# A change to a kernel

A Trainium2 kernel in raw Bass. Each change is traced through the code before it is run; then its result is given, and at the end why.

## The inputs

From the reference program:

~~~python
kernel_name = 'mk_gnn_ffn_d1_gnn_r8_9b589e'
~~~

The reference program's inputs, by name, type and shape:

~~~text
x: float32 [6250, 256]
src: int32 [200000]
dst: int32 [200000]
edge_attr_4: float32 [200000, 4]
edge_attr_8: float32 [200000, 8]
node_vec1: float32 [6250, 1]
L0_gnn_W_sc0: float32 [64, 64]
L0_gnn_W_sc1: float32 [64, 64]
L0_gnn_W_lin1_0: float32 [64, 64]
L0_gnn_W_lin1_1: float32 [64, 64]
L0_gnn_fc_w0: float32 [8, 64]
L0_gnn_fc_w1: float32 [64, 256]
L0_gnn_W_lin2_0: float32 [128, 64]
L0_gnn_W_lin2_1: float32 [128, 64]
L0_ffn_router_w: float32 [8, 256]
L0_ffn_w1: float32 [8, 256, 256]
L0_ffn_b1: float32 [8, 256]
L0_ffn_w2: float32 [8, 256, 256]
L0_ffn_b2: float32 [8, 256]
~~~

## The kernel

This version passes the check below. Parts that the changes do not touch are left out, as marked.

~~~python
from contextlib import ExitStack
import numpy as np
import concourse.bass as bass
from concourse import mybir
F32 = mybir.dt.float32
F32R = mybir.dt.float32r
I32 = mybir.dt.int32
U32 = mybir.dt.uint32
ALU = mybir.AluOpType
ACT = mybir.ActivationFunctionType
AX = mybir.AxisListType
P = 128
N, E = 6250, 200000
MUL, NB, RN = 64, 8, 64
D = 4 * MUL
Y = 2 * D
NT = -(-N // P)
SUBS, QS = 4, 4
WIN = QS * P
GROUP = SUBS * WIN
GT = SUBS * QS
NG = -(-E // GROUP)
BLK = 4
NBLK = -(-NG // BLK)
NGP = NBLK * BLK
EPAD = NGP * GROUP
RANKS = P // SUBS
NE, TOPK = 8, 2
CT = 2
CW = CT * P
NC = -(-NT // CT)
NTP = NC * CT
NPAD = NTP * P
STEP_NODES = CW // BLK
# ... lines 35 to 38 left out
C_S = float(np.float32(np.sin(np.pi / 8.0)))
C_X = float(np.float32(np.cos(np.pi / 8.0)))
INV_M = 1.0 / np.sqrt(MUL)
OUT_SCALE = float(C_X / np.sqrt(2 * MUL) / np.sqrt(16.0) / np.sqrt(RN))
INV_SQRT3 = float(1.0 / np.sqrt(3.0))
HID_SCALE = float(1.0 / np.sqrt(NB))
WINDOW_AT = [2 * (pos % 2) + pos // 2 for pos in range(SUBS)]
# ... lines 46 to 51 left out
DRIFT = 32
JLOW = -DRIFT
JCOLS = 64 + 2 * DRIFT
def since(eng, sem, value):
    if not isinstance(value, int) or value > 0:
        eng.wait_ge(sem, value)
def unrolled(step):
    for g in range(NG):
        step(g // 8, g % 8)
def by_groups(eng, step):
    for i in range(2):
        for s in range(8):
            step(i, s)
    with eng.Fori(2, NG // 8) as i:
        for s in range(8):
            step(i, s)
    for s in range(NG % 8):
        step(NG // 8, s)
class Chain:
    def __init__(self, eng, sem):
        self.eng, self.sem, self.count = eng, sem, 0
    def then(self, ins):
        self.count += 1
        ins.then_inc(self.sem, 1)
        self.eng.wait_ge(self.sem, self.count)
def gnn_moe(nc, x, z, zt, src, dst, dst_nat, firsts, bases, sh, e8, wlin, wsc, fc0, fc1, w_l20, w_l21,
            router_t, w1, b1, w2, b2, out):
    h_table = nc.dram_tensor("h_table", (NT * P, D), F32, kind="Internal").ap()
    xnT_d = nc.dram_tensor("xnT_d", (NC, P, CT, D), F32, kind="Internal").ap()
    y_sums = nc.dram_tensor("y_sums", (NPAD, Y), F32, kind="Internal").ap()
    with ExitStack() as whole:
        def sb(name, shape, dt=F32, ctx=whole):
            return ctx.enter_context(nc.sbuf_tensor(name, shape, dt))
        def semw(name):
            return whole.enter_context(nc.semaphore(name))
        zcol = sb("zcol", [P, NTP])
        ident = sb("ident", [P, P])
        ones = sb("ones", [P, P])
        eps_col = sb("eps_col", [P, 1])
        wl2 = sb("wl2", [P, 2, MUL])
        wsc_s = sb("wsc_s", [P, 2, P])
        router_s = sb("router_s", [P, 2, NE])
        b1_s = sb("b1_s", [P, NE, 2])
        b2_s = sb("b2_s", [NE, D])
        fc0_s = sb("fc0_s", [48, P])
        fc1_s = sb("fc1_s", [P, D])
        riota = sb("riota", [P, RANKS])
        jota = sb("jota", [P, JCOLS])
        eighth = sb("eighth", [P, NE])
        rank = sb("rank", [P, NG * GT])
        ncol = sb("ncol", [P, NG])
        flag = sb("flag", [1, 1], I32)
        src_s = [sb(f"src_s{k}", [P, BLK * GT], I32) for k in range(2)]
        sh_s = [sb(f"sh_s{k}", [P, BLK * GT, 4]) for k in range(2)]
        zrow = sb("zrow", [P, CW])
        e8_s = [sb(f"e8_s{v}", [48, WIN]) for v in range(2)]
        src_in = [semw(f"src_in{k}") for k in range(2)]
        sh_in = [semw(f"sh_in{k}") for k in range(2)]
        e8_in = [semw(f"e8_in{v}") for v in range(2)]
        moe_w_in = semw("moe_w_in")
        xnT_out = semw("xnT_out")
        XNT_STORES = 6
        zrow_in = semw("zrow_in")
        def load_src(sp, b, half):
            sp.dma_start(src_s[half][:, :], src[bass.ds(b, 1), :, :].rearrange("b p t -> (b p) t")).then_inc(src_in[half], 16)
        def load_sh(sp, b, half):
            sp.dma_start(sh_s[half][:, :, :].rearrange("p t c -> p (t c)"), sh[bass.ds(b, 1), :, :].rearrange("b p t -> (b p) t")).then_inc(sh_in[half], 16)
        def load_z(sp, c):
            sp.dma_start(zrow[:, :], z[:, bass.ds(c * CW, CW)].to_broadcast((P, CW))).then_inc(zrow_in, 16)
        def load_e8(sp, g, v):
            for h in range(2):
                sp.dma_start(e8_s[v][32 * h:32 * h + 2 * NB, :], e8[bass.ds(g, 1), h, :, :].rearrange("g f e -> (g f) e")).then_inc(e8_in[v], 16)
        with ExitStack() as cx, ExitStack() as c1:
            X_all = sb("X_all", [P, NT, D], ctx=cx)
            def s1(name, shape, dt=F32):
                return sb(name, shape, dt, c1)
            def sem(name):
                return c1.enter_context(nc.semaphore(name))
            LOADS = [(0, 3), (3, 7), (7, 14), (14, 21), (21, 28), (28, 35), (35, 42), (42, 49)]
            PAIRS = NC
            st = s1("st", [P, NT, 6])
            mv = s1("mv", [P, NT, 2])
            rz = s1("rz", [P, NT])
            std = s1("std", [P, NT])
            wlin_s = s1("wlin_s", [P, 2, P])
            xn = [s1(f"xn{u}", [P, CT, D]) for u in range(3)]
# ... lines 138 to 146 stand in the diff
            ncol_i = s1("ncol_i", [P, NG], I32)
            nodes = s1("nodes", [P, 1])
            off = s1("off", [P, NG])
            bad = s1("bad", [P, 8])
            tps = [c1.enter_context(nc.psum_tensor(f"tps{u}", [P, CT, D], F32)) for u in range(2)]
            lin_ps = [c1.enter_context(nc.psum_tensor(f"lin_ps{u}", [P, CT, D], F32)) for u in range(2)]
# ... lines 153 to 159 stand in the diff
                sem("xn_ready"), sem("tr_ready"), sem("xnT_ready"), sem("lin_ready"), sem("h_ready"))
            h_out = [sem(f"h_out{u}") for u in range(4)]
            bad_ready, bad_ps = sem("bad_ready"), sem("bad_ps")
            def pair_tiles(p):
                return min(CT, NT - CT * p)
            def load_of(t):
                return next(c for c, (a, b) in enumerate(LOADS) if a <= t < b)
            with nc.Block() as block:
                @block.sync
# ... lines 169 to 184 stand in the diff
                                load_sh(sp, k, k)
                                load_e8(sp, k, k)
                            load_z(sp, 0)
                    for u in range(4):
                        sp.wait_ge(h_out[u], 16 * len(range(u, PAIRS, 4)))
                @block.gpsimd
                def _(pool):
                    xt = x.rearrange("(t p) d -> p t d", p=P)
                    for c, (a, b) in enumerate(LOADS[:3]):
                        pool.dma_start(X_all[:, a:b, :], xt[:, a:b, :]).then_inc(x_in[c], 16)
                    chain = Chain(pool, pool_step)
                    chain.then(pool.memset(ident[:, :], 0.0))
                    pool.memset(ones[:, :], 1.0)
                    chain.then(pool.affine_select(out=ident[:, :], in_=ident[:, :], compare_op=ALU.not_equal, fill=1.0,
                                                  base=0, pattern=[[-1, P]], channel_multiplier=1))
                    pool.sem_inc(pool_const, 1)
                    for c, (a, b) in enumerate(LOADS):
                        if c >= 3:
                            pool.dma_start(X_all[:, a:b, :], xt[:, a:b, :]).then_inc(x_in[c], 16)
                    chain.then(pool.iota(riota[:, :], [[1, RANKS]], base=0, channel_multiplier=0, allow_small_or_imprecise_dtypes=True))
                    chain.then(pool.iota(jota[:, :], [[1, JCOLS]], base=JLOW, channel_multiplier=0, allow_small_or_imprecise_dtypes=True))
                    chain.then(pool.iota(eighth[:, :], [[-1, NE]], base=NE, channel_multiplier=0, allow_small_or_imprecise_dtypes=True))
                    chain.then(pool.iota(nodes[:, :], [[1, 1]], base=0, channel_multiplier=STEP_NODES, allow_small_or_imprecise_dtypes=True))
# ... lines 208 to 242 stand in the diff
                    act.dma_start(wlin_s[:, :, :], wlin).then_inc(w_in, 16)
                    act.dma_start(wsc_s[:, :, :], wsc).then_inc(wl_in, 16)
                    act.dma_start(wl2[:, 0, :], w_l20).then_inc(wl_in, 16)
                    for h in range(2):
                        act.dma_start(wl2[(1 - h) * MUL:(2 - h) * MUL, 1, :], w_l21[h * MUL:(h + 1) * MUL, :]).then_inc(wl_in, 16)
                    act.wait_ge(w_in, 16)
                    act.mul(wlin_s[:, :, :], wlin_s[:, :, :], float(INV_M)).then_inc(w_scaled, 1)
                    act.wait_ge(const_ready, 1)
                    def deviation(c):
                        a, b = LOADS[c]
                        act.wait_ge(var_ready, c + 1)
                        act.activation(std[:, a:b], mv[:, a:b, 1], ACT.Sqrt, bias=eps_col[:, 0:1]).then_inc(std_ready, 1)
                    def h_of(p):
                        u, n = p % 4, pair_tiles(p)
                        act.wait_ge(lin_ready, p + 1)
                        since(act, h_out[u], 16 * (p // 4))
                        act.copy(hrow[u][:, 0:n, :], lin_ps[p % 2][:, 0:n, :]).then_inc(h_ready, 1)
                    deviation(0)
                    done = 1
                    for p in range(PAIRS):
                        n = pair_tiles(p)
                        while done < len(LOADS) and done <= load_of(CT * p + n - 1) + 1:
                            deviation(done)
                            done += 1
                        act.wait_ge(tr_ready, p + 1)
                        act.copy(X_all[:, CT * p:CT * p + n, :], tps[p % 2][:, 0:n, :]).then_inc(xnT_ready, 1)
                        if p > 0:
                            h_of(p - 1)
                        if p == 6:
                            act.dma_start(router_s[:, :, :], router_t).then_inc(wl_in, 16)
                            act.dma_start(b1_s[:, :, :], b1).then_inc(wl_in, 16)
                            act.dma_start(b2_s[:, :], b2).then_inc(wl_in, 16)
                            for h in range(2):
                                act.dma_start(fc0_s[32 * h:32 * h + 2 * NB, :], fc0).then_inc(wl_in, 16)
                            for h in range(2):
                                act.dma_start(fc1_s[h * RN:(h + 1) * RN, :], fc1).then_inc(wl_in, 16)
                        if p == 14:
                            act.wait_ge(wl_in, 16 * 11)
                            act.mul(wsc_s[:, :, :], wsc_s[:, :, :], float(INV_M * C_S))
                            act.mul(wl2[0:MUL, 0, :], wl2[0:MUL, 0, :], OUT_SCALE)
                            act.mul(wl2[MUL:P, 0, :], wl2[MUL:P, 0, :], OUT_SCALE * INV_SQRT3)
                            act.mul(wl2[:, 1, :], wl2[:, 1, :], OUT_SCALE)
                    h_of(PAIRS - 1)
                @block.tensor
                def _(pe):
                    pe.wait_ge(pool_const, 1)
                    pe.wait_ge(w_scaled, 1)
                    def lin(p):
                        pe.wait_ge(xnT_ready, p + 1)
                        since(pe, h_ready, p - 1)
                        for t in range(pair_tiles(p)):
                            for b in range(2):
                                last = pe.matmul(lin_ps[p % 2][:, t, b * P:(b + 1) * P], X_all[:, CT * p + t, b * P:(b + 1) * P], wlin_s[:, b, :], start=True, stop=True)
                        last.then_inc(lin_ready, 1)
                    for p in range(PAIRS):
                        pe.wait_ge(xn_ready, p + 1)
                        since(pe, xnT_ready, p - 1)
                        for t in range(pair_tiles(p)):
                            for b in range(2):
                                last = pe.transpose(tps[p % 2][:, t, b * P:(b + 1) * P], xn[p % 3][:, t, b * P:(b + 1) * P], ident[:, :])
                        last.then_inc(tr_ready, 1)
                        if p > 0:
                            lin(p - 1)
                        if p == PAIRS // 2:
                            pe.wait_ge(bad_ready, 1)
                            pe.matmul(flag_ps[0:1, 0:1], bad[:, 4:5], ones[:, 0:1], start=True, stop=True).then_inc(bad_ps, 1)
                    lin(PAIRS - 1)
                @block.vector
                def _(dve):
                    chain = Chain(dve, dve_step)
                    dve.memset(eps_col[:, :], EPS).then_inc(const_ready, 1)
                    def stats(c):
                        dve.wait_ge(x_in[c], 16)
                        for t in range(*LOADS[c]):
                            last = dve.bn_stats(st[:, t, :], X_all[:, t, :])
                        last.then_inc(bn_done, 1)
                        dve.wait_ge(bn_done, c + 1)
# ... lines 320 to 325 stand in the diff
                        if c + 1 < len(LOADS):
                            stats(c + 1)
                        dve.wait_ge(std_ready, c + 1)
                        chain.then(dve.reciprocal(rz[:, a:b], std[:, a:b]))
                        chain.then(dve.tensor_tensor(rz[:, a:b], rz[:, a:b], zcol[:, a:b], ALU.mult))
                        for t in range(a, b):
                            p = t // CT
                            if t % CT == 0:
                                since(dve, tr_ready, p - 2)
# ... lines 335 to 340 stand in the diff
            def s2(name, shape, dt=F32):
                return sb(name, shape, dt, c2)
            def sem(name):
                return c2.enter_context(nc.semaphore(name))
            w1_hi = s2("w1_hi", [P, NE, 2, D], F32R)
            w1_lo = s2("w1_lo", [P, NE, 2, D], F32R)
            w2_s = s2("w2_s", [P, NE, 2, D])
            xnT = s2("xnT", [P, CT, D])
            hid = [s2(f"hid{v}", [P, 2, WIN]) for v in range(2)]
            xs = [s2(f"xs{v}", [P, QS, SUBS, D]) for v in range(2)]
            mid = [s2(f"mid{q}", [P, SUBS, Y]) for q in range(QS)]
            eq = s2("eq", [P, GT, RANKS])
            sel = [s2(f"sel{v}", [P, GT, 4, RANKS]) for v in range(2)]
            part = [s2(f"part{k}", [P, Y]) for k in range(8)]
            S = s2("S", [P, S_COLS])
            yT = s2("yT", [P, 4, CW])
            X = [s2(f"X{k}", [P, CT, D]) for k in range(2)]
            X_last = s2("X_last", [P, 1, D])
            tn = s2("tn", [P, CT, D])
            tnT = s2("tnT", [P, 2, CW])
            t_hi = [s2(f"t_hi{k}", [P, 2, CW], F32R) for k in range(2)]
            t_lo = [s2(f"t_lo{k}", [P, 2, CW], F32R) for k in range(2)]
            g_s = [s2(f"g_s{k}", [P, 2, CW]) for k in range(2)]
            st2 = s2("st2", [P, CT, 6])
            mv2 = s2("mv2", [P, CT, 2])
            std2 = s2("std2", [P, CT])
            rstd2 = s2("rstd2", [P, CT])
            rest, prob = s2("rest", [P, CT, NE]), s2("prob", [P, CT, NE])
            pick = [s2(f"pick{n}", [P, CT, NE]) for n in range(2)]
            top = [s2(f"top{n}", [P, CT]) for n in range(3)]
            comb = [s2(f"comb{k}", [P, CT, NE]) for k in range(2)]
            combT = s2("combT", [NE, CW])
            before = s2("before", [P, P])
            dcol_i = s2("dcol_i", [P, 1], I32)
            dcol = s2("dcol", [P, 1])
            first = s2("first", [P, 2])
            row_s = [s2(f"row_s{k}", [P, 1], U32) for k in range(2)]
            w_ps = [c2.enter_context(nc.psum_tensor(f"w_ps{k}", [P, 2, 2, D], F32)) for k in range(2)]
            y_ps = c2.enter_context(nc.psum_tensor("y_ps", [P, Y], F32))
            pair = c2.enter_context(nc.psum_tensor("pair", [P, 2, 512], F32))
            misc = pair[:, 0, :]
            h_ps = pair[:, 1, :].rearrange("p (m n) -> p m n", m=2)
            e_ps = c2.enter_context(nc.psum_tensor("e_ps", [P, CT, D], F32))
            pool_went_on, dve_went_on, g_went_on = sem("pool_went_on"), sem("dve_went_on"), sem("g_went_on")
            xs_in = [[sem(f"xs_in{v}{q}") for q in range(QS)] for v in range(2)]
            hid_mm, silu_done, w_mm, eq_done, sel_done, mid_done, y_mm, part_done = (
                sem("hid_mm"), sem("silu_done"), sem("w_mm"), sem("eq_done"), sem("sel_done"), sem("mid_done"), sem("y_mm"), sem("part_done"))
            S_done, yT_mm, yT_taken, o_mm, o_taken = sem("S_done"), sem("yT_mm"), sem("yT_taken"), sem("o_mm"), sem("o_taken")
            X_in = [sem(f"X_in{k}") for k in range(2)]
            X_last_in, xnT_in = sem("X_last_in"), sem("xnT_in")
            bn2, var2, std_done, norm_step, tn_done, X_done = sem("bn2"), sem("var2"), sem("std_done"), sem("norm_step"), sem("tn_done"), sem("X_done")
            tnT_mm, tnT_taken, logit_mm, shift_step, shifted, powered, top_step, comb_done = (
                sem("tnT_mm"), sem("tnT_taken"), sem("logit_mm"), sem("shift_step"), sem("shifted"), sem("powered"), sem("top_step"), sem("comb_done"))
            combT_mm, combT_taken, bias_mm, bias_added = sem("combT_mm"), sem("combT_taken"), sem("bias_mm"), sem("bias_added")
            up_mm, gelu_done, down_mm, acc_done = sem("up_mm"), sem("gelu_done"), sem("down_mm"), sem("acc_done")
            out_done = [sem(f"out_done{k}") for k in range(2)]
            out_last = sem("out_last")
            stage_in = [sem(f"stage_in{k}") for k in range(2)]
            w_masked, w_hi_done, w_lo_done = sem("w_masked"), sem("w_hi_done"), sem("w_lo_done")
            t_masked, t_hi_done, t_lo_done = sem("t_masked"), sem("t_hi_done"), sem("t_lo_done")
            g_const, g_zero, g_cleared, g_in, g_src, g_gather, g_old, g_put = (
                sem("g_const"), sem("g_zero"), sem("g_cleared"), sem("g_in"), sem("g_src"), sem("g_gather"), sem("g_old"), sem("g_put"))
            g_hid, g_silu, g_w, g_sel, g_row, g_sum, g_new, g_dve, g_y_in, g_out = (
                sem("g_hid"), sem("g_silu"), sem("g_w"), sem("g_sel"), sem("g_row"), sem("g_sum"), sem("g_new"), sem("g_dve"), sem("g_y_in"), sem("g_out"))
            LASTC = NC - 1
            TOP_STEPS = 17
            def tiles_of(c):
                return NT - CT * LASTC if isinstance(c, int) and c == LASTC else CT
            def x_tile(c, k):
                return X_last if isinstance(c, int) and c == LASTC else X[k]
            def reached(c):
                if isinstance(c, int):
                    return [d for d in REACH if 0 <= BLK * c + d < NG]
                return list(REACH)
            def yT_mms(pe, c, k, half, sources):
                n, begun = 0, False
                for ub in (2 * half, 2 * half + 1):
                    to = misc[:, (ub % 2) * CW:(ub % 2 + 1) * CW]
                    for slot, a, b, at in sources:
                        last = pe.matmul(to[:, a:b], part[slot][:, ub * P:(ub + 1) * P], at, start=not begun, stop=True, skip_group_check=True)
# ... lines 421 to 460 left out
            def w_upper(e):
                return part[7][:, :].rearrange("p (b n) -> p b n", b=2) if e % 2 else X[1][:, :, :]
# ... lines 463 to 469 left out
            def mask_w1(dve, e):
# ... lines 471 to 474 left out
                dve.tensor_tensor(w1_lo[:, e, :, :], g_s[e % 2][:, :, :], w_upper(e), ALU.subtract).then_inc(w_lo_done, 1)
# ... lines 476 to 481 left out
            def mask_t(dve, c, k, n):
# ... lines 483 to 485 left out
                dve.tensor_tensor(t_lo[k][:, :, 0:n], tnT[:, :, 0:n], tn[:, :, 0:n], ALU.subtract).then_inc(t_lo_done, 1)
# ... lines 487 to 497 left out
            def residuals(dve, c, xb, tiles):
                dve.tensor_tensor(xb[:, 0:tiles, :], misc[:, 0:tiles * D].rearrange("p (t d) -> p t d", t=tiles), xb[:, 0:tiles, :], ALU.add).then_inc(o_taken, 1)
# ... lines 500 to 504 left out
                dve.sem_inc(dve_went_on, 1)
# ... lines 506 to 508 left out
            def norms(dve, c, xb, tiles):
                dve.reciprocal(rstd2[:, 0:tiles], std2[:, 0:tiles]).then_inc(norm_step, 1)
                dve.wait_ge(norm_step, c + 1)
                for t in range(tiles):
                    last = dve.tensor_scalar(tn[:, t, :], xb[:, t, :], mv2[:, t, 0:1], rstd2[:, t:t + 1], ALU.subtract, ALU.mult)
                last.then_inc(tn_done, 1)
                dve.wait_ge(tn_done, c + 1)
                dve.tensor_tensor(xb[:, 0:tiles, :], xb[:, 0:tiles, :], tn[:, 0:tiles, :], ALU.add).then_inc(X_done, 1)
            def shifts(dve, c, tiles):
                logit = misc[:, 0:tiles * NE].rearrange("p (t e) -> p t e", e=NE)
                dve.tensor_reduce(top[0][:, 0:tiles], logit, AX.X, ALU.max).then_inc(shift_step, 1)
                dve.wait_ge(shift_step, c + 1)
                dve.tensor_tensor(rest[:, 0:tiles, :], logit, top[0][:, 0:tiles, None].to_broadcast((P, tiles, NE)), ALU.subtract).then_inc(shifted, 1)
            def choose(dve, c, k, tiles):
# ... lines 523 to 527 left out
                def wide(col):
                    return col[:, 0:tiles, None].to_broadcast((P, tiles, NE))
                index = eighth[:, None, :].to_broadcast((P, tiles, NE))
                pr, re = prob[:, 0:tiles, :], rest[:, 0:tiles, :]
                t0, t1, t2 = (col[:, 0:tiles] for col in top)
                step(dve.tensor_reduce(t0, pr, AX.X, ALU.add))
                step(dve.reciprocal(t0, t0))
                step(dve.tensor_tensor(pr, pr, wide(top[0]), ALU.mult))
                left = pr
                for n in range(TOPK):
                    pk = pick[n][:, 0:tiles, :]
                    step(dve.tensor_reduce(top[n][:, 0:tiles], left, AX.X, ALU.max))
                    step(dve.tensor_tensor(pk, left, wide(top[n]), ALU.is_equal))
                    step(dve.tensor_tensor(pk, pk, index, ALU.mult))
                    step(dve.tensor_reduce(t2, pk, AX.X, ALU.max))
                    step(dve.tensor_tensor(pk, index, wide(top[2]), ALU.is_equal))
                    if n == 0:
                        step(dve.scalar_tensor_tensor(re, pk, -2.0, pr, ALU.mult, ALU.add))
                        left = re
                dve.tensor_tensor(pick[0][:, 0:tiles, :], pick[0][:, 0:tiles, :], pick[1][:, 0:tiles, :], ALU.add)
                step(dve.tensor_tensor(t2, t0, t1, ALU.add))
                dve.tensor_tensor(pick[0][:, 0:tiles, :], pick[0][:, 0:tiles, :], pr, ALU.mult)
                step(dve.tensor_scalar(t2, t2, 1e-12, None, ALU.max))
                step(dve.reciprocal(t2, t2))
                dve.tensor_tensor(comb[k][:, 0:tiles, :], pick[0][:, 0:tiles, :], wide(top[2]), ALU.mult).then_inc(comb_done, 1)
            def bias_add(dve, c, xb, tiles):
                dve.tensor_tensor(xb[:, 0:tiles, :], misc[:, 0:tiles * D].rearrange("p (t d) -> p t d", t=tiles), xb[:, 0:tiles, :], ALU.add).then_inc(bias_added, 1)
            def accumulate(dve, c, k, e, xb, tiles):
                for t in range(tiles):
                    last = dve.scalar_tensor_tensor(xb[:, t, :], e_ps[:, t, :], comb[k][:, t, e:e + 1], xb[:, t, :], ALU.mult, ALU.add)
                last.then_inc(acc_done, 1)
            def products(dve, w, x_rows, m):
# ... lines 560 to 563 left out
                dve.tensor_tensor(mk[:, :, 0:8:7, :], wk[:, :, 0:2, :], x_rows[:, :, None, 0:MUL].to_broadcast((P, n, 2, MUL)), ALU.mult)
                dve.tensor_tensor(mk[:, :, 1:4, :], wk[:, :, 2, None, :].to_broadcast((P, n, 3, MUL)), vec, ALU.mult)
                return dve.tensor_tensor(mk[:, :, 4:7, :], wk[:, :, 3, None, :].to_broadcast((P, n, 3, MUL)), vec, ALU.mult)
            def segment(pe, c, acc, lhs, m, first):
                to = acc.rearrange("p (b u) -> p b u", u=MUL)
                if c == 0:
                    return pe.matmul(to[:, 0:8:2, :], lhs, m[:, 0:D], start=first, stop=False, skip_group_check=True)
                moving = m[:, D:Y].rearrange("p (b u) -> p b u", u=MUL)[:, c - 1:4:4 - c, :]
                return pe.matmul(to[:, 1:2 * c + 2:2 * c, :], lhs, moving, start=False, stop=False, skip_group_check=True)
# ... lines 573 to 579 left out
            with nc.Block() as block:
                @block.sync
                def _(sp):
                    bad = sp.value_load(flag[0:1, 0:1], min_val=0, max_val=1)
                    with sp.If(bad == 0):
                        xt = x.rearrange("(t p) d -> p t d", p=P)
                        ot = out.rearrange("(t p) d -> p t d", p=P)
                        def load_chunk(c, k, j):
                            if isinstance(c, int) and c == LASTC:
                                sp.dma_start(X_last[:, :, :], xt[:, CT * c:NT, :]).then_inc(X_last_in, 16)
                            else:
# ... lines 591 to 594 left out
                                sp.dma_start(X[k][:, :, :], xt[:, bass.ds(CT * c, CT), :]).then_inc(X_in[k], 16)
                            since(sp, o_mm, c)
                            sp.dma_start(xnT[:, :, :], xnT_d[bass.ds(c, 1), :, :, :].rearrange("c p t f -> p (c t) f")).then_inc(xnT_in, 16)
                        def store_chunk(c, k):
# ... lines 599 to 601 left out
                            else:
                                sp.dma_start(ot[:, bass.ds(CT * c, CT), :], X[k][:, :, :]).then_inc(out_done[k], 16)
                        def step(i, s):
# ... lines 605 to 622 left out
                            if not isinstance(g, int) or g + 2 < NG:
# ... lines 624 to 634 left out
                    with sp.Else():
# ... lines 636 to 643 left out
                        with sp.Fori(0, NBLK) as b:
                            for col in range(BLK * GT):
                                r, q, pos = col // GT, col % GT // SUBS, col % SUBS
                                par, h, n = pos // 2, pos % 2, b * (BLK * GT) + col
                                sp.dma_start(e8_s[0][0:NB, 0:P], e8[bass.ds(b * BLK + r, 1), h, par * NB:(par + 1) * NB, q * P:(q + 1) * P].rearrange("g f e -> (g f) e")).then_inc(g_in, 16)
                                with nc.allow_non_contiguous_dma(reason="one value a partition"):
                                    sp.dma_start(src_s[0][:, 0:1], src[bass.ds(b, 1), :, col:col + 1].rearrange("b p t -> (b p) t")).then_inc(g_src, 16)
                                    sp.dma_start(dcol_i[:, :], dst[:, bass.ds(n, 1)]).then_inc(g_src, 16)
                                sp.dma_start(sh_s[0][:, 0, :], sh[bass.ds(b, 1), :, col * 4:col * 4 + 4].rearrange("b p t -> (b p) t")).then_inc(g_src, 16)
                                sp.wait_ge(g_put, 16 * (n + 1))
                                sp.sem_inc(g_went_on, 1)
                        with sp.Fori(0, NC) as c:
                            for t in range(CT):
                                sp.dma_start(part[t][:, :], y_sums[bass.ds((CT * c + t) * P, P), :]).then_inc(g_y_in, 16)
                            sp.dma_start(X[0][:, :, :], x.rearrange("(t p) d -> p t d", p=P)[:, bass.ds(CT * c, CT), :]).then_inc(g_y_in, 16)
                            sp.dma_start(xnT[:, :, :], xnT_d[bass.ds(c, 1), :, :, :].rearrange("c p t f -> p (c t) f")).then_inc(g_y_in, 16)
                            sp.wait_ge(acc_done, NE * c + NE)
                            sp.dma_start(out.rearrange("(t p) d -> p t d", p=P)[:, bass.ds(CT * c, CT), :], X[0][:, :, :]).then_inc(g_out, 16)
                            sp.wait_ge(g_out, 16 * c + 16)
                            sp.sem_inc(g_went_on, 1)
                @block.gpsimd
                def _(pool):
                    def hold(sem, value):
                        pool.wait_ge(sem, value)
                        pool.sem_inc(pool_went_on, 1)
                    bad = pool.value_load(flag[0:1, 0:1], min_val=0, max_val=1)
                    with pool.If(bad == 0):
                        def step(i, s):
# ... lines 672 to 674 left out
                            for q in range(QS):
                                if not isinstance(g, int) or g >= 2:
                                    hold(mid_done, 4 * g + q - 7)
                                for pos in range(SUBS):
                                    if isinstance(g, int) and g * GROUP + WINDOW_AT[pos] * WIN >= E:
                                        continue
                                    pool.indirect_dma_start(xs[v][:, q, pos, :], None, h_table,
                                                            bass.IndirectOffsetOnAxis(ap=src_s[half][:, r * GT + q * SUBS + pos:r * GT + q * SUBS + pos + 1], axis=0)
                                                            ).then_inc(xs_in[v][q], 16)
                        by_groups(pool, step)
                    with pool.Else():
                        pool.affine_select(out=before[:, :], in_=ones[:, :], compare_op=ALU.is_gt, fill=0.0,
                                           base=0, pattern=[[-1, P]], channel_multiplier=1).then_inc(g_const, 1)
                        with pool.Fori(0, NGP * GT) as s:
# ... lines 689 to 698 left out
                        pool.wait_ge(g_put, 16 * NGP * GT)
                @block.scalar
                def _(act):
                    bad = act.value_load(flag[0:1, 0:1], min_val=0, max_val=1)
                    with act.If(bad == 0):
# ... lines 704 to 741 left out
                        def step(i, s):
                            g, b, r, half = 8 * i + s, 2 * i + s // 4, s % 4, s // 4
                            cm, _, es = experts(i, s)
                            more = not isinstance(g, int) or g + 1 < NG
# ... lines 746 to 773 left out
                        take_part(NG - 1, (NG - 1) % 8, NBLK - 1, (NG - 1) % 4)
# ... lines 775 to 796 left out
                    with act.Else():
# ... lines 798 to 800 left out
                        with act.Fori(0, NGP * GT) as s:
# ... lines 802 to 821 left out
                def _(pe):
                    bad = pe.value_load(flag[0:1, 0:1], min_val=0, max_val=1)
                    with pe.If(bad == 0):
# ... lines 825 to 839 left out
                        def sum_up(g, v, q):
# ... lines 841 to 843 left out
                            for c in range(4):
                                for pos in range(SUBS):
                                    last = segment(pe, c, y_ps[pos * RANKS:(pos + 1) * RANKS, :], sel[v][:, q * SUBS + pos, c, :], mid[q][:, pos, :], q == 0)
                            last.then_inc(y_mm, 1)
                        def to_yT(c, k, half):
                            pe.wait_ge(part_done, BLK * c + 5 if not isinstance(c, int) else min(NG, BLK * c + 5))
# ... lines 850 to 885 left out
                        def step(i, s):
                            g, v, b, r, half = 8 * i + s, s % 2, 2 * i + s // 4, s % 4, s // 4
                            cm, km, es = experts(i, s)
                            more = not isinstance(g, int) or g + 1 < NG
                            kA, cA = 1 - half, b - 1
                            second_layer(g, v, 0)
                            if not isinstance(g, int) or g > 0:
                                sum_up(g - 1, 1 - v, QS - 1)
# ... lines 894 to 939 left out
                        sum_up(NG - 1, (NG - 1) % 2, QS - 1)
# ... lines 941 to 980 left out
                    with pe.Else():
# ... lines 982 to 984 left out
                        with pe.Fori(0, NGP * GT) as s:
# ... lines 986 to 1021 left out
                def _(dve):
                    bad = dve.value_load(flag[0:1, 0:1], min_val=0, max_val=1)
                    with dve.If(bad == 0):
                        def compare(g):
                            since(dve, sel_done, 4 * g)
                            dve.tensor_tensor(eq[:, :, :], riota[:, None, :].to_broadcast((P, GT, RANKS)),
                                              rank[:, bass.ds(g * GT, GT)][:, :, None].to_broadcast((P, GT, RANKS)), ALU.is_equal).then_inc(eq_done, 1)
                        def select(g, v, half, r, i, q):
# ... lines 1030 to 1034 left out
                            at = r * GT + q * SUBS
                            dve.tensor_tensor(sel[v][:, q * SUBS:(q + 1) * SUBS, :, :], eq[:, q * SUBS:(q + 1) * SUBS, None, :].to_broadcast((P, SUBS, 4, RANKS)),
                                              sh_s[half][:, at:at + SUBS, :, None].to_broadcast((P, SUBS, 4, RANKS)), ALU.mult).then_inc(sel_done, 1)
                        def messages(g, v, k, q):
                            dve.wait_ge(w_mm, 4 * g + q + 1)
                            full = not isinstance(g, int) or g < NG - 1
                            dve.wait_ge(xs_in[v][q], 64 * k + 64 if full else 64 * k + 16 * len([p for p in range(SUBS) if g * GROUP + WINDOW_AT[p] * WIN < E]))
                            since(dve, y_mm, 4 * g + q - 3)
                            products(dve, w_ps[q % 2][:, :, :, :].rearrange("p a h n -> p (a h) n"), xs[v][:, q, :, :], mid[q][:, :, :]).then_inc(mid_done, 1)
                        def place(c):
                            since(dve, yT_mm, 2 * c)
                            dve.wait_ge(zrow_in, 16 * c + 16)
                            for d in reached(c):
                                a, b = REACH[d]
                                lo = a - STEP_NODES * d - JLOW
                                last = dve.scalar_tensor_tensor(S[:, S_AT[d]:S_AT[d] + b - a], jota[:, lo:lo + b - a], ncol[:, bass.ds(BLK * c + d, 1)],
                                                                zrow[:, a:b], ALU.is_equal, ALU.mult)
# ... lines 1052 to 1146 left out
                    with dve.Else():
# ... lines 1148 to 1151 left out
                        with dve.Fori(0, NGP * GT) as s:
# ... lines 1153 to 1157 left out
                            dve.tensor_scalar(S[:, 0:P], dcol[:, 0:1].to_broadcast((P, P)), 1.0, None, ALU.mult).then_inc(g_sel, 1)
                            dve.tensor_scalar(row_s[0][:, :], dcol[:, :], 1.0, None, ALU.mult).then_inc(g_row, 1)
# ... lines 1160 to 1162 left out
                            for c in range(4):
                                last = dve.tensor_scalar(sel[0][:, c, :, :], same.rearrange("p (a r) -> p a r", a=4), sh_s[0][:, 0, c:c + 1], None, ALU.mult)
                            last.then_inc(g_sel, 1)
                            step(3, dve.scalar_tensor_tensor(S[:, 2 * P:3 * P], same, 1.0, before[:, :], ALU.mult, ALU.mult, accum_out=first[:, 0:1]))
                            step(4, dve.tensor_scalar(first[:, 1:2], first[:, 0:1], SKIP, dcol[:, 0:1], ALU.mult, ALU.add))
# ... lines 1168 to 1173 left out
                            dve.tensor_tensor(part[0][:, :], part[1][:, :], y_ps[:, :], ALU.add).then_inc(g_new, 1)
                        with dve.Fori(0, NC) as c:
                            for t in range(CT):
                                last = dve.tensor_scalar(S[:, t * P:(t + 1) * P], ident[:, :], zcol[:, bass.ds(CT * c + t, 1)], None, ALU.mult)
# ... lines 1178 to 1180 left out
                            residuals(dve, c, X[0], CT)
                            dve.wait_ge(std_done, c + 1)
                            norms(dve, c, X[0], CT)
# ... lines 1184 to 1191 left out
                            bias_add(dve, c, X[0], CT)
                            dve.wait_ge(bias_added, c + 1)
                            for e in range(NE):
# ... lines 1195 to 1197 left out
                                accumulate(dve, c, 0, e, X[0], CT)
def kernel(x, src, dst, edge_attr_4, edge_attr_8, node_vec1, L0_gnn_W_sc0, L0_gnn_W_sc1, L0_gnn_W_lin1_0,
# ... lines 1200 to 1209 left out
    def by_tile(a):
        a = np.asarray(a)
        a = a.reshape((NGP, SUBS, P, QS) + a.shape[1:])[:, WINDOW_AT]
# ... lines 1213 to 1223 left out
    dst_pad = padded(dst, EPAD, N - 1)
    dst_nat = padded(dst_pad[:NG * GROUP], EPAD + GROUP, NPAD)
    dst_nat[NG * GROUP] = N - 1
    starts = dst_nat[:NG * GROUP + WIN:WIN]
    here = starts[:-1].reshape(NG, SUBS)
    in_place = here[:, WINDOW_AT]
    e8 = padded(edge_attr_8, EPAD).reshape(NGP, 2, 2, P, QS, NB)
    w_sc = [on_diagonal(L0_gnn_W_sc0, L0_gnn_W_sc1), on_diagonal(L0_gnn_W_sc1, L0_gnn_W_sc1)]
    w_lin = [on_diagonal(L0_gnn_W_lin1_0, L0_gnn_W_lin1_1), on_diagonal(L0_gnn_W_lin1_1, L0_gnn_W_lin1_1)]
    arrays = {
# ... lines 1234 to 1237 left out
        "dst": np.moveaxis(by_tile(dst_pad), 1, 0).reshape(P, NGP * GT),
        "dst_nat": dst_nat,
        "firsts": np.stack([here, starts[1:].reshape(NG, SUBS)], axis=1),
        "bases": np.concatenate([in_place.reshape(SUBS, NG), in_place.T]),
# ... lines 1242 to 1261 left out
~~~

## The check

Each version is built for the chip and then run in the instruction-level simulator with its race detector on. The run must end, and the outputs must be finite and agree with the reference within bounds. A version can fail by a data race, a semaphore race, a deadlock, NaN or inf, wrong values, a read of memory that it has not written, or a refusal by the build. The simulator fills memory that was never written with NaN and refuses most reads of bytes that still belong to an earlier tile.

## Change 1, to the kernel above

~~~diff
--- before.py
+++ after.py
@@ -138,9 +138,7 @@
             hrow = [s1(f"hrow{u}", [P, CT, D]) for u in range(4)]
             dst_a = s1("dst_a", [NG, GROUP + 1], I32)
             dst_i = s1("dst_i", [P, NG * GT], I32)
-            dst_f = s1("dst_f", [NG, GROUP + 1])
             diff = s1("diff", [NG, GROUP])
-            base_bf = s1("base_bf", [P, NG, SUBS])
             base_i = s1("base_i", [NG, 2, SUBS], I32)
             base_f = s1("base_f", [NG, 2, SUBS])
             base_b = s1("base_b", [P, NG, SUBS], I32)
@@ -153,7 +151,7 @@
             flag_ps = c1.enter_context(nc.psum_tensor("flag_ps", [P, 512], F32))
             x_in = [sem(f"x_in{c}") for c in range(len(LOADS))]
             w_in, wl_in, z_in, dst_in, base_in = sem("w_in"), sem("wl_in"), sem("z_in"), sem("dst_in"), sem("base_in")
-            pool_const, pool_step, check_step = sem("pool_const"), sem("pool_step"), sem("check_step")
+            pool_const, pool_step, check_const = sem("pool_const"), sem("pool_step"), sem("check_const")
             dve_step, bn_done, var_ready, std_ready = sem("dve_step"), sem("bn_done"), sem("var_ready"), sem("std_ready")
             const_ready, w_scaled = sem("const_ready"), sem("w_scaled")
             xn_ready, tr_ready, xnT_ready, lin_ready, h_ready = (
@@ -169,16 +167,17 @@
                 def _(sp):
                     sp.dma_start(dst_a[:, :], bass.AP(dst_nat.tensor, 0, [[GROUP, NG], [1, GROUP + 1]])).then_inc(dst_in, 16)
                     sp.dma_start(base_i[:, :, :], firsts).then_inc(dst_in, 16)
-                    sp.dma_start(dst_i[:, :], dst[:, 0:NG * GT]).then_inc(base_in, 16)
-                    sp.dma_start(base_b[:, :, :].rearrange("p g j -> p (g j)"),
-                                 bases.rearrange("j g -> (j g)")[None, 0:NG * SUBS].to_broadcast((P, NG * SUBS))).then_inc(base_in, 16)
-                    for j in range(SUBS):
-                        sp.dma_start(ncol_i[j * RANKS:(j + 1) * RANKS, :],
-                                     bases[SUBS + j:SUBS + j + 1, :].to_broadcast((RANKS, NG))).then_inc(base_in, 16)
                     for p in range(PAIRS):
                         u, n = p % 4, pair_tiles(p)
                         sp.wait_ge(h_ready, p + 1)
                         sp.dma_start(h_table.rearrange("(t p) d -> p t d", p=P)[:, CT * p:CT * p + n, :], hrow[u][:, 0:n, :]).then_inc(h_out[u], 16)
+                        if p == PAIRS // 3:
+                            sp.dma_start(dst_i[:, :], dst[:, 0:NG * GT]).then_inc(base_in, 16)
+                            sp.dma_start(base_b[:, :, :].rearrange("p g j -> p (g j)"),
+                                         bases.rearrange("j g -> (j g)")[None, 0:NG * SUBS].to_broadcast((P, NG * SUBS))).then_inc(base_in, 16)
+                            for j in range(SUBS):
+                                sp.dma_start(ncol_i[j * RANKS:(j + 1) * RANKS, :],
+                                             bases[SUBS + j:SUBS + j + 1, :].to_broadcast((RANKS, NG))).then_inc(base_in, 16)
                         if p == PAIRS // 2:
                             for k in range(2):
                                 load_src(sp, k, k)
@@ -208,35 +207,8 @@
                     for j in range(SUBS):
                         chain.then(pool.iota(off[j * RANKS:(j + 1) * RANKS, :], [[-STEP_NODES, NG]], base=0, channel_multiplier=1,
                                              allow_small_or_imprecise_dtypes=True))
-                    chain.then(pool.memset(bad[:, :], 0.0))
-                    pool.wait_ge(dst_in, 16 * 2)
-                    pool.tensor_copy(base_f[:, :, :], base_i[:, :, :])
-                    chain.then(pool.tensor_copy(dst_f[:, :], dst_a[:, :]))
-                    chain.then(pool.tensor_tensor(diff[:, :], dst_f[:, 1:GROUP + 1], dst_f[:, 0:GROUP], ALU.subtract))
-                    chain.then(pool.tensor_scalar(diff[:, :], diff[:, :], 0.0, None, ALU.is_lt))
-                    n = GROUP // 2
-                    while n > 1:
-                        chain.then(pool.tensor_tensor(diff[:, 0:n], diff[:, 0:n], diff[:, n:2 * n], ALU.add))
-                        n //= 2
-                    chain.then(pool.tensor_tensor(bad[0:NG, 0:1], diff[:, 0:1], diff[:, 1:2], ALU.add))
-                    chain.then(pool.tensor_tensor(bad[0:NG, 2:3], base_f[:, 0, 0:1], nodes[0:NG, :], ALU.subtract))
-                    chain.then(pool.tensor_tensor(diff[:, 0:SUBS], base_f[:, 1, :], base_f[:, 0, :], ALU.subtract))
-                    chain.then(pool.tensor_scalar(diff[:, 0:SUBS], diff[:, 0:SUBS], float(RANKS - 1), None, ALU.is_gt))
-                    chain.then(pool.tensor_tensor(diff[:, 0:2], diff[:, 0:2], diff[:, 2:4], ALU.add))
-                    chain.then(pool.tensor_tensor(bad[0:NG, 1:2], diff[:, 0:1], diff[:, 1:2], ALU.add))
-                    chain.then(pool.tensor_scalar(bad[:, 3:4], bad[:, 2:3], float(DRIFT - 1), None, ALU.is_gt))
-                    chain.then(pool.tensor_scalar(bad[:, 5:6], bad[:, 2:3], float(-DRIFT), None, ALU.is_lt))
-                    chain.then(pool.tensor_tensor(bad[:, 0:1], bad[:, 0:1], bad[:, 1:2], ALU.add))
-                    chain.then(pool.tensor_tensor(bad[:, 3:4], bad[:, 3:4], bad[:, 5:6], ALU.add))
-                    pool.tensor_tensor(bad[:, 4:5], bad[:, 0:1], bad[:, 3:4], ALU.add).then_inc(bad_ready, 1)
-                    pool.wait_ge(base_in, 16 * 6)
-                    chain.then(pool.tensor_copy(base_bf[:, :, :], base_b[:, :, :]))
-                    chain.then(pool.tensor_copy(rank[:, :], dst_i[:, :]))
-                    for q in range(QS):
-                        to = rank[:, :].rearrange("p (g q j) -> p g q j", q=QS, j=SUBS)[:, :, q, :]
-                        pool.tensor_tensor(to, to, base_bf[:, :, :], ALU.subtract)
-                    chain.then(pool.tensor_copy(ncol[:, :], ncol_i[:, :]))
-                    pool.tensor_tensor(ncol[:, :], ncol[:, :], off[:, :], ALU.add)
+                    pool.memset(bad[:, :], 0.0)
+                    pool.sem_inc(check_const, 1)
                 @block.scalar
                 def _(act):
                     act.dma_start(zcol[:, :], zt).then_inc(z_in, 16)
@@ -320,6 +292,20 @@
                         for t in range(*LOADS[c]):
                             last = dve.bn_aggr(mv[:, t, :], st[:, t, :])
                         last.then_inc(var_ready, 1)
+                    dve.wait_ge(check_const, 1)
+                    dve.wait_ge(dst_in, 16 * 2)
+                    dve.tensor_copy(base_f[:, :, :], base_i[:, :, :])
+                    chain.then(dve.scalar_tensor_tensor(diff[:, :], dst_a[:, 1:GROUP + 1], 1.0, dst_a[:, 0:GROUP], ALU.mult, ALU.is_lt,
+                                                        accum_out=bad[0:NG, 0:1]))
+                    dve.tensor_tensor(bad[0:NG, 2:3], base_f[:, 0, 0:1], nodes[0:NG, :], ALU.subtract)
+                    chain.then(dve.tensor_tensor(diff[:, 0:SUBS], base_f[:, 1, :], base_f[:, 0, :], ALU.subtract))
+                    chain.then(dve.tensor_reduce(bad[0:NG, 1:2], diff[:, 0:SUBS], AX.X, ALU.max))
+                    dve.tensor_scalar(bad[:, 1:2], bad[:, 1:2], float(RANKS - 1), None, ALU.is_gt)
+                    dve.tensor_scalar(bad[:, 3:4], bad[:, 2:3], float(DRIFT - 1), None, ALU.is_gt)
+                    chain.then(dve.tensor_scalar(bad[:, 5:6], bad[:, 2:3], float(-DRIFT), None, ALU.is_lt))
+                    dve.tensor_tensor(bad[:, 0:1], bad[:, 0:1], bad[:, 1:2], ALU.add)
+                    chain.then(dve.tensor_tensor(bad[:, 3:4], bad[:, 3:4], bad[:, 5:6], ALU.add))
+                    dve.tensor_tensor(bad[:, 4:5], bad[:, 0:1], bad[:, 3:4], ALU.add).then_inc(bad_ready, 1)
                     stats(0)
                     dve.wait_ge(z_in, 16)
                     for c, (a, b) in enumerate(LOADS):
@@ -335,6 +321,10 @@
                             last = dve.tensor_scalar(xn[p % 3][:, t % CT, :], X_all[:, t, :], mv[:, t, 0:1], rz[:, t:t + 1], ALU.subtract, ALU.mult)
                             if t % CT == pair_tiles(p) - 1:
                                 last.then_inc(xn_ready, 1)
+                    dve.wait_ge(base_in, 16 * 6)
+                    dve.tensor_tensor(rank[:, :].rearrange("p (g q j) -> p g q j", q=QS, j=SUBS), dst_i[:, :].rearrange("p (g q j) -> p g q j", q=QS, j=SUBS),
+                                      base_b[:, :, None, :].to_broadcast((P, NG, QS, SUBS)), ALU.subtract)
+                    dve.tensor_tensor(ncol[:, :], ncol_i[:, :], off[:, :], ALU.add)
                     dve.wait_ge(bad_ps, 1)
                     dve.tensor_scalar(flag[:, :], flag_ps[0:1, 0:1], 0.0, None, ALU.is_gt)
         with ExitStack() as c2:
~~~

### Trace

1. The hunks in order.
- Scratch: `dst_f` and `base_bf` go. `diff`, `base_i`, `base_f` and `base_b` stay.
- Semaphores: `check_step` becomes `check_const`.
- SP: six DMAs into `dst_i`, `base_b` and `ncol_i`, all on `base_in`, move from the head to inside the store loop at `p == PAIRS // 3`.
- Pool: the order check and the `rank`/`ncol` arithmetic go. What is left is `pool.memset(bad[:, :], 0.0)` and `pool.sem_inc(check_const, 1)`.
- DVE head: the check is written anew, from `dve.wait_ge(check_const, 1)` to `.then_inc(bad_ready, 1)`.
- DVE tail: `rank` and `ncol` are computed after `dve.wait_ge(base_in, 16 * 6)`.

2. Sizes. NT = 49, NC = PAIRS = 25, GROUP = 4*512 = 2048, NG = 98, GT = 16, STEP_NODES = 64. `bad` is [128, 8], of which rows 0..97 are written by the check and rows 98..127 keep the memset's zeros. Two tiles leave SBUF and none is added, so space is no concern.

3. Do the moved DMAs still meet their wait? `PAIRS // 3` is 8, so they go out after `sp.wait_ge(h_ready, 9)` and the ninth store. There are 1 + 1 + 4 = 6 DMAs, adding 96. The wait is `16 * 6` = 96, the full count, so no partial count can satisfy it. They now stand after `dst_in`, on a semaphore of their own.

4. Could the move close a cycle? `h_ready` 9 needs pairs 0..8 on PE, ACT and DVE, and pair 9 as far as ACT's copy after `tr_ready` 10. DVE waits for `base_in` only after its whole loop over LOADS. At the head it waits for `check_const`, which Pool raises after its iotas and the x loads, none of which waits on DVE in the printed lines. `dst_in` comes from SP's first two DMAs. PE waits for `bad_ready` at p = 12, and DVE raises it before `stats(0)`. No cycle.

5. The tail on DVE. `rank` viewed as [128, 98, 4, 4] takes `dst_i` and a broadcast `base_b`, three free dims, the same rank as the `sel` product in `select`. The inputs are int32 and node numbers are below 2^24, which the Trainium skill gives as exact after conversion to fp32. `ncol` takes `ncol_i` and `off`. The writer of `off` is Pool's iotas; each is a `chain.then`, so Pool waited for it before `check_const`. The `rank` and `ncol` writes are to distinct tiles and read neither one's result. This part is sound.

6. The head on DVE, same-engine dependences. `base_f` is written by `tensor_copy`, then the `scalar_tensor_tensor` is chained. DVE is strict FIFO by the Trainium skill's VectorE/PSUM notes, so the wait on that later instruction covers the copy. Next `bad[0:NG, 2:3]` reads `base_f`, fine. The subtraction into `diff[:, 0:4]` overwrites a tile whose previous writer was waited for, and is itself chained before `tensor_reduce` reads it. The reduce is chained before `bad[:, 1:2]` is compared in place.

7. The rest of that chain. Columns 1 and 3 are written unchained, but column 5 after them is chained, so columns 1, 3 and 5 are all complete before `bad[:, 0:1]` and `bad[:, 3:4]` are summed. The second sum is chained, and covers the first, before `bad[:, 4:5]`. PE reads column 4 after `bad_ready`, attached to the producer. Ordered throughout.

8. Values. (next * 1.0) < previous marks a descent, accumulated into column 0; the fallback path uses an `accum_out` on the same instruction, with a mult as its second operation, as a count. Column 1 is max > 31 in place of a sum of four tests; zero or positive either way. `flag` tests only > 0, so the meaning holds.

9. Who writes `bad` first? The removed line was `chain.then(pool.memset(bad[:, :], 0.0))`, which carried an increment on the memset and a Pool wait for it. The new pair is `pool.memset(bad[:, :], 0.0)` with no `then_inc`, then `pool.sem_inc(check_const, 1)`. Does the increment follow the completion of the memset?

10. The other printed Pool uses differ. `pool.sem_inc(pool_const, 1)` follows a `chain.then` on `affine_select`, so Pool had waited for the last engine instruction. `hold` does a `wait_ge` before its `sem_inc`. Here the last wait before `sem_inc` is for the fourth `off` iota. The memset is issued after that wait and nothing waits for it. The Trainium skill, on PSUM, states that semaphore ops run on the sequencer, which waits only for prior instructions to be dispatched, not completed, and that such an increment is not a completion signal. FIFO order among engine instructions does not help a sequencer instruction.

11. What can then overlap? `check_const` becomes 1 while the eight cores may still be writing zeros to `bad[0:128, 0:8]`. DVE passes, and if `dst_in` is already 32 it issues the accumulation into `bad[0:98, 0:1]` and the subtraction into `bad[0:98, 2:3]`. Those are writes against Pool's write of the same bytes. Also `bad[:, 2:3]` reads rows 98..127 that only the memset writes. `dst_in` orders SP's DMAs, not Pool. `bad_ready` and the block's end come later. In time the memset is short and the long DVE compare is likely to cover it, but no semaphore expresses that, and a detector that goes by ordering still sees an unordered pair.

12. Weighing. The counts, the moved DMAs, the arithmetic and the DVE chaining close. One access does not: the memset of `bad` on Pool against DVE's writes and reads of `bad`, with an increment unattached to the memset as the only link. Values would probably come out right, so the expected failure is the race detector's report. The remaining doubt is whether the builder's `sem_inc` carries completion of earlier Pool work, which the printed lines do not show. The forecast is a data race on `bad`.

Verdict before the run: it fails with a data race (chance of passing: 27 in 100).

### Result

The version failed with a data race.

~~~text
RaceCondition: Single-core race (core 0)
WRITE(bad) without proper synchronization with prior op WRITE(bad) which is Pool instruction #25, but this WRITE is only synchronized with Pool instructions through #24.
Prior Instruction I-157 :  PL Memset wait:S[pool_step]>=10 out=[dt.float32@bad_set:[[8, 128], [1, 8]]] mode=Const constant=0 
Current Instruction I-623 : DVE TensorScalarPtr out=[dt.float32@diff_set:[[2048, 98], [1, 2048]], dt.float32@bad_set:[[8, 98], [1, 1]]] in=[dt.int32@dst_a_set+1:[[2049, 98], [1, 2048]], 1, dt.int32@dst_a_set:[[2049, 98], [1, 2048]]] op0=AluOpType.mult reverse0=False op1=AluOpType.is_lt reverse1=False apply_transpose=False is_tensor_scalar_addr=False is_scalar_tensor_tensor=True is_tensor_tensor_scan=False negate_second_output=False  update:S[dve_step]++1
~~~

## Trying a fix

Steps 9 to 11 found it: Pool instruction #25, I-157, is the memset of `bad`, while DVE's I-623 writes `bad` synchronized only through #24. The repair must tie `check_const` to the memset's completion; the other printed `sem_inc` lines follow waits.

~~~diff
--- before.py
+++ after.py
@@ -208,6 +208,5 @@
                         chain.then(pool.iota(off[j * RANKS:(j + 1) * RANKS, :], [[-STEP_NODES, NG]], base=0, channel_multiplier=1,
                                              allow_small_or_imprecise_dtypes=True))
-                    pool.memset(bad[:, :], 0.0)
-                    pool.sem_inc(check_const, 1)
+                    pool.memset(bad[:, :], 0.0).then_inc(check_const, 1)
                 @block.scalar
                 def _(act):
~~~

The increment now fires when the memset completes, and DVE already waits for count 1, so both its writes and its reads of rows 98 to 127 follow. The `nodes` and `off` iotas were waited for before the memset. No count or space changes and no cycle arises. The remaining risk is a second fault that the first hid, in the accumulated comparison or in the tail, whose chaining otherwise appears complete. Chance of passing: 90 in 100.

The patched version passed the check.

The run confirms that the reported race is gone and that no second fault fails the check; the patched version was not run on a chip. The patch cures the fault and gives up no part of the change. Chaining the memset ahead of the `sem_inc` would also order it. "the other printed `sem_inc` lines follow waits" is partly a guess: the lines before `dve.sem_inc(dve_went_on, 1)` are left out.

## Why change 1 failed

The rule, from the Trainium skill on PSUM: a sequencer-only instruction waits for earlier engine instructions to be dispatched, not completed. Before the change, `chain.then(pool.memset(bad[:, :], 0.0))` waited for the memset, and Pool itself did the later writes of `bad`. On a chip a late memset could erase a count, or leave rows 98 to 127 unwritten when DVE reads them; how often is not run.

The trace in hindsight. Steps 9 to 11 decided it and hold. One statement in step 2 is false, without effect on the verdict: the check does not write only rows 0 to 97. Lines such as `dve.tensor_scalar(bad[:, 1:2], bad[:, 1:2], ...)` write columns 0, 1, 3, 4 and 5 over all 128 rows, so there rows 98 to 127 get values computed from the memset's zeros; columns 2, 6 and 7 keep the memset's own in those rows. The message settles the doubt left in step 12: `sem_inc` does not carry the completion of the memset. Step 11's remark that the compare is "likely to cover it" in time is a guess that no run tests.

To carry over. When a compute engine hands a buffer to another engine by a semaphore, see that the semaphore is incremented by the last engine instruction that writes it or by a later engine instruction in the same in-order queue, or after a wait for either or an explicit drain, and not by a separate `sem_inc` behind a write neither waited for nor drained.
